# Projected-tile epilogue in the attention loop: evacuation from PSUM bank 7 and the residual add moved onto the vector engine, with the semaphores rewired

A Trainium2 kernel in raw Bass, reviewed for correctness before it was run.

## The reference

~~~python
import numpy as np
import jax
import jax.numpy as jnp
def _softmax(x, axis=-1):
    return jax.nn.softmax(x, axis=axis)
def _gelu(x):
    return jax.nn.gelu(x, approximate=True)
def _silu(x):
    return jax.nn.silu(x)
def _sigmoid(x):
    return jax.nn.sigmoid(x)
def _layernorm(x, axis=-1, eps=1e-05):
    m = jnp.mean(x, axis=axis, keepdims=True)
    v = jnp.var(x, axis=axis, keepdims=True)
    return (x - m) / jnp.sqrt(v + eps)
def _scatter_add(tgt, idx, src, axis=0):
    return tgt.at[idx].add(src)
def _segment_sum(src, seg, n):
    return jax.ops.segment_sum(src, seg, n)
kernel_name = 'mk_prb_d1_jaxref_r4_186c12'
def setup_inputs(seed: int=0):
    np.random.seed(seed)
    _w = jnp.asarray
    def _L0_attn_setup():
        import jax, jax.numpy as jnp
        import numpy as np
        B, N, DIM, H = (2, 512, 256, 16)
        DH = DIM // H
        SCALE = DH ** (-0.5)
        def _rotary_emb(n, d, dtype):
            inv_freq = 1.0 / 10000.0 ** (jnp.arange(0, d, 2, dtype=jnp.float32) / d)
            freqs = jnp.outer(jnp.arange(n, dtype=jnp.float32), inv_freq)
            return jnp.concatenate([freqs, freqs], axis=-1).astype(dtype)
        def _rotate_half(x):
            x1, x2 = jnp.split(x, 2, axis=-1)
            return jnp.concatenate([-x2, x1], axis=-1)
        def _apply_rotary(freqs, t):
            return t * jnp.cos(freqs) + _rotate_half(t) * jnp.sin(freqs)
        key = jax.random.key(seed)
        ks = jax.random.split(key, 4)
        x = jax.random.normal(ks[0], (B, N, DIM), dtype=jnp.float32)
        Wq = jax.random.normal(ks[1], (DIM, DIM), dtype=jnp.float32) * DIM ** (-0.5)
        Wkv = jax.random.normal(ks[2], (DIM, DIM), dtype=jnp.float32) * DIM ** (-0.5)
        Wout = jax.random.normal(ks[3], (DIM, DIM), dtype=jnp.float32) * DIM ** (-0.5)
        bout = jnp.zeros((DIM,), dtype=jnp.float32)
        return {'x': x, 'Wq': Wq, 'Wkv': Wkv, 'Wout': Wout, 'bout': bout}
    _L0_attn_in = _L0_attn_setup()
    def _L0_ffn_setup():
        import jax, jax.numpy as jnp
        import numpy as np
        DIM = 256
        HIDDEN = 768
        SCALE = 1.0 / 127.0
        def _dequant(w_int, dtype):
            return w_int.astype(dtype) * jnp.asarray(SCALE, dtype)
        key = jax.random.key(seed)
        k_x, k_g, k_u, k_d = jax.random.split(key, 4)
        x = jax.random.normal(k_x, (4, 512, DIM), dtype=jnp.float32)
        w_gate = jax.random.randint(k_g, (HIDDEN, DIM), -127, 128, dtype=jnp.int32)
        w_up = jax.random.randint(k_u, (HIDDEN, DIM), -127, 128, dtype=jnp.int32)
        w_down = jax.random.randint(k_d, (DIM, HIDDEN), -127, 128, dtype=jnp.int32)
        return {'x': x, 'w_gate': w_gate, 'w_up': w_up, 'w_down': w_down}
    _L0_ffn_in = _L0_ffn_setup()
    _d = {'L0_attn_x': _L0_attn_in['x'], 'L0_attn_Wq': _L0_attn_in['Wq'], 'L0_attn_Wkv': _L0_attn_in['Wkv'], 'L0_attn_Wout': _L0_attn_in['Wout'], 'L0_attn_bout': _L0_attn_in['bout'], 'L0_ffn_w_gate': _L0_ffn_in['w_gate'], 'L0_ffn_w_up': _L0_ffn_in['w_up'], 'L0_ffn_w_down': _L0_ffn_in['w_down']}
    _x0 = _d['L0_attn_x']
    _d['L0_attn_x'] = jax.random.normal(jax.random.fold_in(jax.random.key(seed), 1), (4, 1024, 256), dtype=_x0.dtype)
    del _x0
    return _d
def reference(L0_attn_x, L0_attn_Wq, L0_attn_Wkv, L0_attn_Wout, L0_attn_bout, L0_ffn_w_gate, L0_ffn_w_up, L0_ffn_w_down):
    def _L0_attn_ref(x, Wq, Wkv, Wout, bout):
        import jax, jax.numpy as jnp
        import numpy as np
        B, N, DIM, H = (2, 512, 256, 16)
        DH = DIM // H
        SCALE = DH ** (-0.5)
        def _rotary_emb(n, d, dtype):
            inv_freq = 1.0 / 10000.0 ** (jnp.arange(0, d, 2, dtype=jnp.float32) / d)
            freqs = jnp.outer(jnp.arange(n, dtype=jnp.float32), inv_freq)
            return jnp.concatenate([freqs, freqs], axis=-1).astype(dtype)
        def _rotate_half(x):
            x1, x2 = jnp.split(x, 2, axis=-1)
            return jnp.concatenate([-x2, x1], axis=-1)
        def _apply_rotary(freqs, t):
            return t * jnp.cos(freqs) + _rotate_half(t) * jnp.sin(freqs)
        b, n, dim = x.shape
        q = x @ Wq
        kv = x @ Wkv
        split = lambda t: t.reshape(b, n, H, DH).transpose(0, 2, 1, 3).reshape(b * H, n, DH)
        q, kv = (split(q), split(kv))
        freqs = _rotary_emb(n, DH, x.dtype)[None]
        q = _apply_rotary(freqs, q)
        kv = _apply_rotary(freqs, kv)
        q = q * SCALE
        att = jnp.einsum('bmd,bnd->bmn', q, kv)
        attn = jax.nn.softmax(att, axis=-1)
        out = jnp.einsum('bij,bjd->bid', attn, kv)
        out = out.reshape(b, H, n, DH).transpose(0, 2, 1, 3).reshape(b, n, dim)
        return out @ Wout + bout
    def _L0_ffn_ref(x, w_gate, w_up, w_down):
        import jax, jax.numpy as jnp
        import numpy as np
        DIM = 256
        HIDDEN = 768
        SCALE = 1.0 / 127.0
        def _dequant(w_int, dtype):
            return w_int.astype(dtype) * jnp.asarray(SCALE, dtype)
        wg = _dequant(w_gate, x.dtype)
        wu = _dequant(w_up, x.dtype)
        wd = _dequant(w_down, x.dtype)
        gate = jnp.einsum('bsd,hd->bsh', x, wg)
        up = jnp.einsum('bsd,hd->bsh', x, wu)
        h = jax.nn.silu(gate) * up
        return jnp.einsum('bsh,dh->bsd', h, wd)
    x = L0_attn_x
    xn = _layernorm(x, axis=-1)
    x = x + _L0_attn_ref(xn, L0_attn_Wq, L0_attn_Wkv, L0_attn_Wout, L0_attn_bout) + _L0_ffn_ref(xn, L0_ffn_w_gate, L0_ffn_w_up, L0_ffn_w_down)
    return x
_drawn_inputs = setup_inputs
def setup_inputs(seed=0):
    import zlib
    import numpy as np
    out = dict(_drawn_inputs(seed))
    spreads = {'L0_attn_bout': (0.0, 0.8)}
    factors = {'L0_attn_Wq': 8.0, 'L0_attn_Wkv': 8.0, 'L0_attn_Wout': 8.0}
    for name, (base, spread) in spreads.items():
        noise = np.random.default_rng([zlib.crc32(name.encode()), seed]).standard_normal(out[name].shape)
        drawn = base * np.exp(spread * noise) if base else spread * noise
        out[name] = jnp.asarray(drawn.astype(out[name].dtype))
    for name, factor in factors.items():
        out[name] = (out[name] * factor).astype(out[name].dtype)
    return out
~~~

## The kernel before

This version passed the check below.

Parts that the change does not touch are left out, as marked.

~~~python
from contextlib import ExitStack
import numpy as np
import concourse.bass as bass
from concourse import mybir
ALU = mybir.AluOpType
ACT = mybir.ActivationFunctionType
AX = mybir.AxisListType
F32 = mybir.dt.float32
BF16 = mybir.dt.bfloat16
FP16 = mybir.dt.float16
I32 = mybir.dt.int32
P = 128
BATCH, SEQ, DIM = 4, 1024, 256
HEADS, DH = 16, 16
HIDDEN = 768
EPS = 1e-5
DEQUANT = 1.0 / 127.0
H_SCALE = 0.25
CHUNK = 512
CT = CHUNK // P
CPB = SEQ // CHUNK
BT = SEQ // P
NCHUNK = BATCH * CPB
KD = DIM // P
KH = HIDDEN // P
HG = HEADS * DH // P
HPG = P // DH
PAIRS = BATCH * HEADS // 2
PPB = HEADS // 2
RING = 4
STEPS = BT
NPART = 2
PROD = 3 * DH
MPARTS = 3
ROWS = PROD + MPARTS
HEAD_ROWS = 64
M_UNIT = (2.0 ** 15, 2.0 ** 5, 1.0)
MAXES = 2 * BT
LEAD = 12
T_AT = 6
INV_AT = 4
COPY_O_AT = 1
TILE_SLOT = 3
FIRST_SLOT = 2
FIRST = FIRST_SLOT * STEPS + 1
TURNS = PAIRS // RING - 1
LAG = 10
TILES_FROM = (LAG - FIRST_SLOT) // RING
LAST = FIRST_SLOT + TURNS * RING
CREDIT = 2
QH = SEQ // CHUNK
PER_STEP = 2 * QH
PBUF = 4
TURN_INDEX = PER_STEP * T_AT + 2
PER_PAIR = PER_STEP * STEPS + 1
WHOLE = None
TILE_VALUES = {5: (0, WHOLE), 6: (1, 0), 7: (1, 1), 8: (2, 0), 9: (2, 1), 10: (3, 0), 11: (3, 1), 12: (4, WHOLE),
               13: (5, 0), 14: (5, 1), 15: (6, 0), 16: (6, 1), 17: (7, 0), 18: (7, 1)}
PLAIN_VALUES = {4: (0, 0), 5: (0, 1), 6: (1, 0), 7: (1, 1), 8: (2, 0), 9: (2, 1), 10: (3, 0), 11: (3, 1),
                12: (4, 0), 13: (4, 1), 14: (5, WHOLE), 15: (6, 0), 16: (6, 1), 17: (7, 0), 18: (7, 1)}
LOOP_TILES = PAIRS - LAG
BACK_ROWS = P - 2 * DH
LATE_AT = {6: 22, 11: 23}
FRONT_AT = {0: 2, 1: 3, 2: 4, 4: 5, 7: 6, 8: 7, 13: 0, 14: 1}
PLAIN = NCHUNK - 2
GATE_BANKS = (6, 0, 2, 6, 0, 2)
GATE_BANKS_6 = (0, 2, 0, 2, 4, 6)
GATE_BANKS_7 = (4, 4, 6, 4, 6, 4)
def build(nc, x, w_q, w_kv, w_out, b_out, w_gate, w_up, w_down, rope, ident, out):
    xt = x.rearrange("b (t p) d -> b p t d", p=P)
    out_t = out.rearrange("b (t p) d -> b p t d", p=P)
    parts_d = nc.dram_tensor("parts_d", [2, BATCH * HEADS, NPART * DH, SEQ], FP16).ap()
    o_d = nc.dram_tensor("o_d", [BATCH, HG, P, SEQ], F32).ap()
    o_heads = o_d.rearrange("b g (h d) (q n) -> (b g h) d q n", d=DH, q=QH)
    inv_d = nc.dram_tensor("inv_d", [BATCH * HEADS, SEQ], F32).ap()
    inv_groups = inv_d.rearrange("(b g h) n -> b g h n", g=HG, h=HPG)
    with ExitStack() as ctx:
        def sb(name, shape, dt):
            return ctx.enter_context(nc.sbuf_tensor(name, shape, dt))
        def sem(name):
            return ctx.enter_context(nc.semaphore(name))
# ... lines 82 to 156 left out
        ilast = [carve(HG * CHUNK, F32, "p (g n) -> p g n", side, g=HG) for _ in range(2)]
        rlast = carve(BT * DIM, F32, "p (t d) -> p t d", side, t=BT)
        recip = carve(CT * PER_STEP, F32, "p (c j) -> p c j", side, c=CT)
        onorm = carve(CHUNK, F32, None, side)
        assert used[0] <= side.shape[1]
        ps = ctx.enter_context(nc.psum_tensor("ps", [P, 8, CHUNK], F32))
# ... lines 163 to 206 left out
        mparts_set = sem("mparts_set")
        stacks_in = [sem(f"stacks_in{i}") for i in range(RING)]
        max_scores = sem("max_scores")
        max_done = sem("max_done")
        rowmax_done = sem("rowmax_done")
        msplit = sem("msplit")
        msplit_done = sem("msplit_done")
        mturned = sem("mturned")
        mrows_done = sem("mrows_done")
        m_in = [sem(f"m_in{i}") for i in range(RING)]
        scores_done = sem("scores_done")
        exp_done = sem("exp_done")
        v_staged = sem("v_staged")
        pv_done = sem("pv_done")
        o_copied = sem("o_copied")
        o_stored = [sem(f"o_stored{i}") for i in range(2)]
        inv_done = sem("inv_done")
        inv_stored = [sem(f"inv_stored{i}") for i in range(2)]
        tile_in = [sem(f"tile_in{i}") for i in range(2)]
        divided = sem("divided")
        wout_done = sem("wout_done")
        wout_copied = sem("wout_copied")
        late_done = sem("late_done")
        res_done = sem("res_done")
        res_free = [sem(f"res_free{i}") for i in range(2)]
        front_in = sem("front_in")
        back_in = sem("back_in")
        front_divided = sem("front_divided")
        back_divided = sem("back_divided")
        wlast_set = sem("wlast_set")
        wlast_in = sem("wlast_in")
        sums_turned = sem("sums_turned")
        inverted = sem("inverted")
        spread = sem("spread")
        normed = sem("normed")
        last_done = sem("last_done")
        last_res = sem("last_res")
        last_stored = sem("last_stored")
        block = ctx.enter_context(nc.Block())
        def bank_proj(c, t):
            return ps[:, t if c < NCHUNK - 1 else 4 + t, :]
        def first_gate_bank(c, j):
            return (GATE_BANKS if c < PLAIN else GATE_BANKS_6 if c == PLAIN else GATE_BANKS_7)[j]
        def bank_gate(c, j):
            return ps[:, first_gate_bank(c, j), :]
        def bank_up(c, j):
            return ps[:, first_gate_bank(c, j) + 1, :]
        def bank_x(c, k):
            return ps[:, (4 if c < NCHUNK - 1 else 6) + k, :]
        def bank_turn(c, g):
            return ps[:, g if c == PLAIN else 4 + g, :]
        def bank_down(c, t):
            if c < PLAIN:
                return ps[:, 4 + t // 2, (t % 2) * DIM:(t % 2 + 1) * DIM]
            return ps[:, (6 if c == PLAIN else 4) + t % 2, 0:DIM]
        def ring_index(ls, j):
            kt = ls % STEPS
            n = PER_STEP * kt + j
            return n + (n >= TURN_INDEX)
        def score_bank(ls, j):
# ... lines 267 to 272 left out
        def _(sp):
            def store_chunk(b, s):
                c = b * CPB + s
                for g in range(4):
                    sp.wait_ge(lo_done, 4 * c + g + 1)
                    for k in range(NPART):
                        dst = parts_d[g // HG, bass.ds((b * HG + g % HG) * HPG, HPG), k * DH:(k + 1) * DH,
                                      s * CHUNK:(s + 1) * CHUNK]
                        sp.dma_start(dst, parts[g][:, k, :]).then_inc(parts_stored[g], 16)
            def load_pair(p, ring):
                for a in range(2):
                    top = HEAD_ROWS * a
                    q = parts_d[0, bass.ds(2 * p + a, 1), :, :].rearrange("o r n -> (o r) n")
                    k = parts_d[1, bass.ds(2 * p + a, 1), :, :].rearrange("o r n -> (o r) n")
                    for tile, first, part in ((qs, 0, q[0:DH, :]), (qs, DH, q), (ks, 0, k), (ks, 2 * DH, k[0:DH, :])):
                        n = part.shape[0]
                        sp.dma_start(tile[ring][top + first:top + first + n, :], part).then_inc(stacks_in[ring], 16)
            def load_mrows(p, slot):
                sp.wait_ge(mrows_done, p + 1)
# ... lines 292 to 318 left out
            def store_res(b, t, n, k):
                if isinstance(n, int) and n >= LOOP_TILES:
                    sp.wait_ge(late_done, n - LOOP_TILES + 1)
                else:
                    sp.wait_ge(res_done, n + 1)
                sp.dma_start(out_t[bass.ds(b, 1), :, bass.ds(t, 1), :].rearrange("o p t d -> p (o t d)"),
                             res[k]).then_inc(res_free[k], 16)
            def load_x(c):
                sp.dma_start(x_all[:, c * CT:(c + 1) * CT, :],
                             xt[c // CPB][:, c % CPB * CT:(c % CPB + 1) * CT, :]).then_inc(x_in[c], 16)
            load_x(0)
            sp.dma_start(identf[:, :], ident).then_inc(ident_in, 16)
            sp.dma_start(wqkv[:, :, 0:DIM], w_q.rearrange("(k p) n -> p k n", p=P)).then_inc(wqkv_in, 16)
            sp.dma_start(wqkv[:, :, DIM:], w_kv.rearrange("(k p) n -> p k n", p=P)).then_inc(wqkv_in, 16)
            load_x(1)
            sp.dma_start(rope_sb[:, :, :, :, :], rope).then_inc(rope_in, 16)
            sp.dma_start(int_g, w_gate.rearrange("(k p) n -> p k n", p=P)).then_inc(ints_in[0], 16)
            sp.dma_start(int_u, w_up.rearrange("(k p) n -> p k n", p=P)).then_inc(ints_in[1], 16)
            sp.dma_start(bias[:, :], b_out.rearrange("(o n) -> o n", o=1).to_broadcast((P, DIM))).then_inc(bias_in, 16)
            load_x(2)
            sp.dma_start(int_d, w_down.rearrange("(k p) n -> p k n", p=P)).then_inc(ints_in[2], 16)
            for c in range(3, NCHUNK):
                load_x(c)
            for g in range(HG):
                sp.dma_start(wo[:, g, :], w_out[g * P:(g + 1) * P, :]).then_inc(res_free[g], 16)
            sp.wait_ge(wlast_set, 1)
            for j in range(PER_STEP):
# ... lines 346 to 362 left out
            load_mrows(0, 0)
            def slot(p, j, load, rows, tiles):
                for b, t, n, k in tiles:
                    sp.wait_ge(divided, CREDIT + n - 1)
                    if n is tiles[0][2]:
                        m = (j + 1) % 2
# ... lines 369 to 406 left out
            p = PAIRS - 1
            sp.wait_ge(divided, CREDIT + p - LAG - 1)
            load_tile(*tile_of(p - LAG)[0:2], (p - LAG) % 2)
            sp.wait_ge(divided, CREDIT + p - LAG)
            load_tile(*tile_of(p - LAG + 1)[0:2], (p - LAG + 1) % 2)
            store_o(p - 1, p - 1)
            sp.wait_ge(divided, CREDIT + p - LAG + 1)
            load_tile(*tile_of(p - LAG + 2)[0:2], (p - LAG + 2) % 2)
            store_inv(p - 1, p - 1)
# ... lines 416 to 426 left out
            for k in range(2):
                sp.wait_ge(res_free[k], 16 * (1 + (BATCH - 1) * BT // 2))
        @block.tensor
        def _(pe):
            def turn_x(c):
# ... lines 432 to 436 left out
                for k in range(KD):
                    for t in range(CT):
                        mm = pe.transpose(bank_x(c, k)[:, t * P:(t + 1) * P], xn[:, t, k * P:(k + 1) * P], identf[:, :])
                        if c + k + t == 0:
                            mm.then_inc(wout_done, CREDIT)
                    mm.then_inc(xT_ready, 1)
            def project(c):
# ... lines 444 to 454 left out
            def gate_up(c, j):
# ... lines 456 to 483 left out
                for which, w, bank, done in ((0, wg, bank_gate(c, j), gate_done), (1, wu, bank_up(c, j), up_done)):
                    n = 0
                    for k in range(KD):
                        for xp in (xh[c % 2], xl[c % 2]):
                            mm = pe.matmul(bank, w[:, k, j * P:(j + 1) * P], xp[:, k, :],
                                           start=(n == 0), stop=(n == 2 * KD - 1))
                            n += 1
                    mm.then_inc(done, 1)
            def turn_qk(c):
                pe.wait_ge(rope_done, CT * (c + 1))
# ... lines 494 to 520 left out
            pe.wait_ge(wmax_done, 2)
            pe.matmul(ps[:, 7, 0:2], onesf[:, :], wmax[:, :], start=True, stop=True).then_inc(wsum_done, 1)
            for c in range(PLAIN):
                project(c)
# ... lines 525 to 543 left out
            def turn_max(p, slot_of, before=None):
                pe.wait_ge(msplit_done, p + 1)
                if before is not None:
                    pe.wait_ge(exp_done, before)
                pe.transpose(ps[:, turn_bank, 0:P // 2].bitcast(FP16), mparts[slot_of % 2][:, :], identh[:, :]
                             ).then_inc(mturned, 1)
            def scores(turn, ls, half, turned_here=True):
                p = turn * RING + ls // STEPS
                ring = (ls // STEPS) % RING
                kt = ls % STEPS
                if kt == 0 and half == 0:
                    pe.wait_ge(m_in[ring], 32 * (turn + ls // (RING * STEPS) + 1))
                last = ring_index(ls, 2 * half + 1) - 3
                if turned_here and TURN_INDEX in (last - 1, last):
                    pe.wait_ge(mrows_done, p + 2)
                tiles = last + 1 - (last >= TURN_INDEX)
                if not isinstance(turn, int) or turn or ls // STEPS or tiles > 0:
                    pe.wait_ge(exp_done, PER_STEP * STEPS * p + tiles)
                for a in range(2):
                    top = HEAD_ROWS * a
                    mm = pe.matmul(ps[:, score_bank(ls, 2 * half + a), :], ks[ring][top:top + ROWS, kt * P:(kt + 1) * P],
                                   qs[ring][top:top + ROWS, half * CHUNK:(half + 1) * CHUNK], start=True, stop=True)
                mm.then_inc(scores_done, 1)
            def values(p, pl, kt, part, tile=None):
                if kt == 0:
                    pe.wait_ge(v_staged, p + 1)
                    pe.wait_ge(o_copied, p)
                    if tile:
                        pe.wait_ge(wout_copied, tile[0] + 1)
                if part in (WHOLE, 0):
                    pe.wait_ge(exp_done, PER_STEP * (STEPS * p + kt + 1))
                cols = slice(0, CHUNK) if part is WHOLE else slice(part * CHUNK // 2, (part + 1) * CHUNK // 2)
                last = part in (WHOLE, 1)
                for j in range(PER_STEP):
                    mm = pe.matmul(ps[32 * j:32 * j + 32, 7, cols], vstage[pl % 2][:, j % 2, kt, :],
                                   probs[PER_STEP * (kt % PBUF) + j][:, cols], start=(kt == 0 and part in (WHOLE, 0)),
                                   stop=(kt == STEPS - 1 and last))
                if last:
                    mm.then_inc(pv_done, 1)
            def maxima(turn, m, h):
                pl, kt = m // STEPS, m % STEPS
                p, ring, k = turn * RING + pl, pl % RING, 2 * kt + h
                n = MAXES * p + k
                if k == 0:
                    pe.wait_ge(stacks_in[ring], 16 * 8 * (turn + pl // RING + 1))
                if not isinstance(n, int) or n >= 2:
                    pe.wait_ge(max_done, n - 1)
                for a in range(2):
                    top = HEAD_ROWS * a
                    mm = pe.matmul(ps[:, 2 * h + a, :], qs[ring][top:top + PROD, kt * P:(kt + 1) * P],
                                   ks[ring][top:top + PROD, h * CHUNK:(h + 1) * CHUNK], start=True, stop=True)
                mm.then_inc(max_scores, 1)
            def project_tile(n, k, bank):
                pe.wait_ge(divided, CREDIT + n + 1)
                for g in range(HG):
                    mm = pe.matmul(ps[:, bank, 0:DIM], atile[k][:, g, :], wo[:, g, :], start=(g == 0), stop=(g == HG - 1))
                mm.then_inc(wout_done, 1)
            def last_out(t):
                return ps[:, t // 2, (t % 2) * DIM:(t % 2 + 1) * DIM]
            def project_front(t):
                if t == 0:
                    pe.wait_ge(late_done, (BATCH - 1) * BT - LOOP_TILES)
                pe.matmul(last_out(t), olast[t // CT][:, 0, t % CT * P:(t % CT + 1) * P], wo[:, 0, :],
                          start=(t % 2 == 0), stop=False)
            def project_back(t):
                pe.matmul(last_out(t), olast[t // CT][0:BACK_ROWS, 1, t % CT * P:(t % CT + 1) * P], wo[0:BACK_ROWS, 1, :],
                          start=False, stop=False)
            def step(turn, ls, last_turn=False, tile=None):
                pl = ls // STEPS
                p = turn * RING + pl
                m = ls + LEAD
                more = not last_turn or m < RING * STEPS
                for half in range(2):
                    slot = 2 * (ls % STEPS) + half
                    scores(turn, ls, half, not last_turn or pl + 1 < RING)
                    block = (TILE_VALUES if tile else PLAIN_VALUES).get(slot)
                    of, pair = p, pl
                    if block is None and not (isinstance(p, int) and p == 0):
                        block, of, pair = PLAIN_VALUES.get(slot + 2 * STEPS), p - 1, pl - 1
                    long = (tile and slot == TILE_SLOT) or (block and block[1] is WHOLE)
                    if more and long:
                        maxima(turn, m, half)
                    if tile and slot == TILE_SLOT:
                        pe.wait_ge(o_copied, p)
                        project_tile(*tile, 7)
                    if block:
                        values(of, pair, *block, tile)
                    if last_turn and pl + 1 == RING:
                        if slot == 0:
                            pe.wait_ge(max_done, MAXES * PAIRS)
                            pe.wait_ge(front_divided, CPB)
                        if slot in LATE_AT:
                            n = LATE_AT[slot]
                            pe.wait_ge(late_done, n - LOOP_TILES)
                            project_tile(n, n % 2, 0)
                        if slot in FRONT_AT:
                            project_front(FRONT_AT[slot])
                    if slot == 2 * T_AT and (not last_turn or pl + 1 < RING):
                        turn_max(p + 1, pl + 1, PER_STEP * (STEPS * p + T_AT))
                    if more and not long:
# ... lines 644 to 731 left out
        def _(act):
# ... lines 733 to 744 left out
            def copy_x(c):
                for k in range(KD):
                    act.wait_ge(xT_ready, KD * c + k + 1)
                    if c and k == 0:
                        act.wait_ge(proj_done, CT * c)
                        act.wait_ge(xl_ready, KD * c)
                    act.activation(xnT[:, k, :], bank_x(c, k), ACT.Copy).then_inc(xT_copied, 1)
                    act.activation(xh[c % 2][:, k, :], bank_x(c, k), ACT.Copy).then_inc(xT_copied, 1)
            def silu(c, j):
                act.wait_ge(gate_done, KH * c + j + 1)
                act.wait_ge(hid_done, KH * c + max(j - 1, 0))
                act.activation(gact[j % 2][:, :], bank_gate(c, j), ACT.Silu, scale=DEQUANT).then_inc(silu_done, 1)
            def high(c, j):
                if j == 0:
                    act.wait_ge(down_done, CT * c)
                act.wait_ge(hid_done, KH * c + j + 1)
                act.activation(hh[:, j, :], hid[j % 3][:, :], ACT.Copy).then_inc(hh_done, 1)
            def high_qk(c):
                if c == 0:
                    act.wait_ge(wud_ready, 2)
                for g in range(4):
                    act.wait_ge(turned, 4 * c + g + 1)
                    act.wait_ge(parts_stored[g], 16 * NPART * c)
                    act.activation(parts[g][:, 0, :], bank_turn(c, g), ACT.Copy).then_inc(hi_done, 1)
            roots(0, CT)
            normalise(0)
# ... lines 771 to 806 left out
            silu(d, 0)
            high(c, KH - 1)
            for j in range(1, KH):
                high(d, j - 1)
                silu(d, j)
            high(d, KH - 1)
            def exps(turn, ls, tile=None, last_turn=False):
                p = turn * RING + ls // STEPS
                kt = ls % STEPS
                s = turn * RING * STEPS + ls
                for j in range(PER_STEP):
                    if j == 0 and not (isinstance(s, int) and s < PBUF):
                        act.wait_ge(pv_done, s - PBUF + 1)
                    if j % 2 == 0:
                        act.wait_ge(scores_done, QH * s + j // 2 + 1)
                    act.activation(probs[PER_STEP * (kt % PBUF) + j], ps[:, score_bank(ls, j), :], ACT.Exp
                                   ).then_inc(exp_done, 1)
                    if j == 0 and kt == COPY_O_AT and not (isinstance(p, int) and p == 0):
                        copy_o(p - 1, ls // STEPS - 1, turn)
                    if j == 1 and kt == T_AT and (not last_turn or ls // STEPS + 1 < RING):
                        rows(p + 1, ls // STEPS + 1, turn)
                    if tile and j == 0 and kt == (TILE_SLOT + 1) // 2:
                        copy_tile(*tile)
            def copy_o(p, slot, turn):
                act.wait_ge(pv_done, STEPS * (p + 1))
                if not (isinstance(p, int) and p < 2):
                    act.wait_ge(o_stored[slot % 2], 16 * (PER_STEP + 1) * (turn * (RING // 2) + slot // 2))
                act.activation(osb[slot % 2], ps[:, 7, :], ACT.Copy).then_inc(o_copied, 1)
            def rows(p, slot, turn):
                act.wait_ge(mturned, p + 1)
                if not (isinstance(p, int) and p < 2):
                    act.wait_ge(m_in[(slot - 2) % RING], 32 * (turn + (slot - 2) // RING + 1))
                n = MPARTS * MAXES
                act.activation(mrows[slot % 2][:, :], ps[0:n, turn_bank, 0:P // 2].bitcast(FP16), ACT.Copy
                               ).then_inc(mrows_done, 1)
            def copy_tile(n, k):
                act.wait_ge(wout_done, CREDIT + n + 1)
                act.wait_ge(res_free[k], 16 * ((n - k) // 2 + 1))
                act.activation(res[k], ps[:, 7, 0:DIM], ACT.Copy).then_inc(wout_copied, 1)
            rows(0, 0, 0)
            act.wait_ge(y_done, CT * NCHUNK)
            for g in range(4):
                act.wait_ge(parts_stored[g], 16 * NPART * NCHUNK)
            for ls in range(FIRST):
                exps(0, ls)
            for i in range(TILES_FROM):
                for ls in range(FIRST, FIRST + RING * STEPS):
                    exps(i, ls)
            for i in range(TURNS - TILES_FROM):
                for ls in range(FIRST, FIRST + RING * STEPS):
                    exps(i + TILES_FROM, ls, loop_tile(i, ls))
            for ls in range(FIRST, RING * STEPS):
                n = LAST - LAG + ls // STEPS - FIRST_SLOT
                exps(TURNS, ls, (n, n % 2), True)
            copy_o(PAIRS - 1, RING - 1, TURNS)
        @block.vector
        def _(dve):
            dve.memset(epsb[:, :], EPS).then_inc(var_done, 1)
            def moments(first, n):
                for t in range(first, first + n):
                    if t % CT == 0:
                        dve.wait_ge(x_in[t // CT], 16)
                    dve.bn_stats(stats[:, t, :], x_all[:, t, :]).then_inc(stats_done, 1)
                    if t > first:
                        dve.wait_ge(stats_done, t)
# ... lines 872 to 894 left out
            def rotated(c, t):
# ... lines 896 to 898 left out
                dve.wait_ge(rope_read, CT * c + t + 1)
                dve.tensor_tensor(qk[:, t, :], rope_a[t % 2], rope_b[t % 2], ALU.add).then_inc(rope_done, 1)
            def low_x(c):
                for k in range(KD):
# ... lines 903 to 917 left out
            def add_ffn(c, t):
                dve.wait_ge(down_done, CT * c + (t // 2 * 2 + 2 if c < PLAIN else t + 1))
                if t == 0:
                    dve.wait_ge(biased, CT * (c + 1))
# ... lines 922 to 932 left out
            def balance():
# ... lines 934 to 936 left out
                dve.wait_ge(wsum_done, 1)
                dve.tensor_scalar(wsum[:, :], ps[:, 7, 0:2], 1e-30, None, ALU.max).then_inc(wsum_done, 1)
                dve.wait_ge(wsum_done, 2)
                dve.reciprocal(ratio[:, 0:1], wsum[:, 0:1]).then_inc(wsum_done, 1)
# ... lines 941 to 987 left out
            low_qk(NCHUNK - 1)
            def maxima(turn, m, h):
                pl, kt = m // STEPS, m % STEPS
                k = 2 * kt + h
                p = turn * RING + pl
                n = MAXES * p + k
                dve.wait_ge(max_scores, n + 1)
                dve.tensor_reduce(negmax[pl % 2][:, h, :, kt], ps[:, 2 * h:2 * h + 2, :],
                                  AX.X, ALU.max, negate=True).then_inc(max_done, 1)
                if k == 0 and not (isinstance(p, int) and p == 0):
                    combine(p - 1, pl - 1)
            def combine(p, pl):
                if not (isinstance(p, int) and p < 2):
                    dve.wait_ge(msplit_done, p - 1)
                dve.wait_ge(max_done, MAXES * (p + 1))
                dve.tensor_tensor(rowmax[pl % 2][:, :, :], negmax[pl % 2][:, 0, :, :], negmax[pl % 2][:, 1, :, :],
                                  ALU.min).then_inc(rowmax_done, 1)
            def invert(p, slot):
                dve.wait_ge(o_stored[slot % 2], 16 * (PER_STEP + 1) * pairs_before(p, slot))
                if not isinstance(p, int) or p >= 2:
                    dve.wait_ge(inv_stored[slot % 2], 16 * QH * (pairs_before(p, slot) - 1))
                dve.reciprocal(invs[slot % 2], sums[slot % 2]).then_inc(inv_done, 1)
            def pairs_before(p, slot):
                return (p - slot % 2) // 2 + 1
            def step(turn, ls, last_turn=False):
                m = ls + LEAD
                q = ls // STEPS
                if not last_turn or m < RING * STEPS:
                    maxima(turn, m, 0)
                    maxima(turn, m, 1)
                if last_turn and m == RING * STEPS:
                    combine(PAIRS - 1, RING - 1)
                if ls % STEPS == INV_AT and (q or not isinstance(turn, int)) and not (last_turn and q == RING - 1):
                    invert(turn * RING + q - 1, q - 1)
            def unit(n):
                maxima(0, n // 2, n % 2)
            c, d = PLAIN, NCHUNK - 1
            gated(c, 3)
            unit(0)
            gated(c, 4)
            unit(1)
            gated(c, 5)
            unit(2)
            unit(3)
            gated(d, 0)
            unit(4)
            for t in range(CT):
                add_ffn(c, t)
                unit(5 + t)
            gated(d, 1)
            unit(9)
            gated(d, 2)
# ... lines 1040 to 1048 left out
            unit(16)
            unit(17)
            unit(18)
            for t in range(CT):
                add_ffn(d, t)
                unit(19 + t)
            for n in range(19 + CT, 2 * LEAD):
                unit(n)
            for ls in range(FIRST):
                step(0, ls)
            for i in range(TURNS):
                for ls in range(FIRST, FIRST + RING * STEPS):
                    step(i, ls)
            for ls in range(FIRST, RING * STEPS):
                step(TURNS, ls, True)
            def divide_last(g, landed, done):
                rows = P if g == 0 else BACK_ROWS
                dve.wait_ge(landed, 16 * 2 * CPB)
                for k in range(CPB):
                    dve.tensor_tensor(olast[k][0:rows, g, :], olast[k][0:rows, g, :], ilast[k][0:rows, g, :], ALU.mult
                                      ).then_inc(done, 1)
            def add_late(n):
                dve.wait_ge(wout_done, CREDIT + n + 1)
                dve.wait_ge(res_free[n % 2], 16 * (n // 2 + 1))
                dve.tensor_tensor(res[n % 2], ps[:, 0, 0:DIM], x_all[:, n, :], ALU.add).then_inc(late_done, 1)
            divide_last(0, front_in, front_divided)
            invert(PAIRS - 2, RING - 2)
            for n in range(LOOP_TILES, (BATCH - 1) * BT):
                add_late(n)
            divide_last(1, back_in, back_divided)
            dve.wait_ge(sums_turned, 1)
            dve.reciprocal(recip, ps[:, 4, 0:CT * PER_STEP].rearrange("p (c j) -> p c j", c=CT)).then_inc(inverted, 1)
            dve.wait_ge(spread, 1)
            dve.tensor_tensor(onorm, osb[(PAIRS - 1) % 2], ps[:, 5, :], ALU.mult).then_inc(normed, 1)
            for t in range(BT):
                dve.wait_ge(last_done, t // 2 + 1)
                dve.tensor_tensor(rlast[:, t, :], ps[:, t // 2, (t % 2) * DIM:(t % 2 + 1) * DIM],
                                  x_all[:, (BATCH - 1) * BT + t, :], ALU.add).then_inc(last_res, 1)
        @block.gpsimd
        def _(pool):
            pool.memset(onesf[:, :], 1.0).then_inc(ones_set, 1)
            for k in range(MPARTS):
                if k:
                    pool.wait_ge(units_set, k)
                pool.memset(unit_rows[0:MPARTS - k, :], M_UNIT[MPARTS - 1 - k]).then_inc(units_set, 1)
            for k, unit in enumerate((1.0 / M_UNIT[0], M_UNIT[0], 1.0 / M_UNIT[1], M_UNIT[1])):
                pool.memset(munit[:, k, :, :], unit)
            pool.memset(wlast[:, :], 0.0).then_inc(wlast_set, 1)
            for i in range(2):
                ins = pool.memset(mparts[i][:, :], 0.0)
            ins.then_inc(divided, CREDIT)
            pool.wait_ge(divided, CREDIT)
            for w, of, i in ((wu, int_u, 1), (wd, int_d, 2)):
                pool.wait_ge(ints_in[i], 16)
# ... lines 1103 to 1109 left out
            def keep_values(c):
                pool.wait_ge(rope_done, CT * (c + 1))
                pool.tensor_copy(v_all[:, c * CT:(c + 1) * CT, :], qk[:, :, DIM:2 * DIM]).then_inc(v_kept, 1)
            def add_bias(c):
                pool.wait_ge(xn_ready, c + 1)
                for t in range(CT):
                    row = x_all[:, c * CT + t, :]
                    pool.tensor_tensor(row, row, bias[:, :], ALU.add).then_inc(biased, 1)
            for c in range(PLAIN):
                add_bias(c)
# ... lines 1120 to 1132 left out
            def stage_values(p, batch, slot, pair):
                for a in range(2):
                    src = v_all[:, bass.ds(batch * BT, BT), bass.ds(pair * 2 * DH + a * DH, DH)]
                    ins = pool.tensor_copy(vstage[slot % 2][:, a, :, 0:DH], src)
                ins.then_inc(v_staged, 1)
            def split_max(p, slot):
                pool.wait_ge(rowmax_done, p + 1)
                if not (isinstance(p, int) and p < 2):
                    pool.wait_ge(mturned, p - 1)
                rm = rowmax[slot % 2][:, :, :]
# ... lines 1143 to 1148 left out
                pool.tensor_tensor(mrest[:, :, :], rm, mwhole[:, :, :], ALU.subtract).then_inc(msplit, 1)
                pool.wait_ge(msplit, n + 3)
                pool.tensor_tensor(mp[:, :, 1, :], mrest[:, :, :], munit[:, 2, :, :], ALU.mult).then_inc(msplit, 1)
                pool.wait_ge(msplit, n + 4)
                pool.tensor_tensor(mwhole[:, :, :], mp[:, :, 1, :], munit[:, 3, :, :], ALU.mult).then_inc(msplit, 1)
                pool.wait_ge(msplit, n + 5)
                pool.tensor_tensor(mp[:, :, 2, :], mrest[:, :, :], mwhole[:, :, :], ALU.subtract).then_inc(msplit_done, 1)
            split_max(0, 0)
            pool.wait_ge(y_done, CT * NCHUNK)
            for g in range(4):
                pool.wait_ge(parts_stored[g], 16 * NPART * NCHUNK)
            for i in range(2):
                for a in range(2):
                    pool.tensor_copy(vstage[i][:, a, :, DH:2 * DH], scale[:, 1:2].unsqueeze(2).to_broadcast((P, BT, DH))
                                     ).then_inc(ones_set, 1)
            pool.wait_ge(ones_set, 5)
            stage_values(0, 0, 0, 0)
            def divide(n, k):
                pool.wait_ge(tile_in[k], 16 * (1 + HG) * ((n - k) // 2 + 1))
                pool.wait_ge(wout_done, CREDIT + n - 1)
                pool.tensor_tensor(atile[k], otile[k], itile[k], ALU.mult).then_inc(divided, 1)
            def add_tile(n, k, row):
                pool.wait_ge(wout_copied, n + 1)
                pool.tensor_tensor(res[k], res[k], x_all[:, bass.ds(row, 1), :].rearrange("p o d -> p (o d)"), ALU.add
                                   ).then_inc(res_done, 1)
            def slot(turn, j, tiles):
                for tile in tiles:
                    divide(*tile)
                for tile in tiles:
                    if not isinstance(tile[0], int) or tile[0] < LOOP_TILES:
                        add_tile(*tile, tile[0])
                q = j + 1
                p = turn * RING + q
                if isinstance(p, int) and p >= PAIRS:
                    return
                split_max(p, q)
                pool.wait_ge(pv_done, STEPS * (p - 1))
                stage_values(p, p // PPB, q, p % PPB)
            for j in range(FIRST_SLOT):
                slot(0, j, [])
            for i in range(TILES_FROM):
                for j in range(FIRST_SLOT, FIRST_SLOT + RING):
                    slot(i, j, [])
            for i in range(TURNS - TILES_FROM):
                for j in range(RING):
                    slot(i + TILES_FROM, FIRST_SLOT + j, [(i * RING + j, j % 2)])
            for j in range(FIRST_SLOT, RING):
                n = LAST - LAG + j - FIRST_SLOT
                slot(TURNS, j, [(n, n % 2)])
            for n in range(LOOP_TILES, (BATCH - 1) * BT):
                divide(n, n % 2)
def rotary_tables():
# ... lines 1201 to 1209 left out
def kernel(L0_attn_x, L0_attn_Wq, L0_attn_Wkv, L0_attn_Wout, L0_attn_bout,
# ... lines 1211 to 1227 left out
    for name, a in laid_out.items():
        a = np.ascontiguousarray(a)
        arrays[f"{name}_dram"] = a
        args.append(nc.dram_tensor(f"{name}_dram", a.shape, mybir.dt.from_np(a.dtype), kind="ExternalInput").ap())
    args.append(nc.dram_tensor("out_dram", (BATCH, SEQ, DIM), F32, kind="ExternalOutput").ap())
# ... lines 1233 to 1236 left out
~~~

## The change

Each projected output tile of the loop used to be copied from PSUM bank 7 by the scalar engine, then added to its residual row by GpSimd in a second pass over `res`. The change does both in one vector-engine `tensor_tensor`, reading PSUM and `x_all` and writing `res`. This takes work off the scalar engine, which is busy with the exponentials, and off GpSimd. `wout_copied` disappears, `res_done` now both frees bank 7 and releases the store, and one `add_tile` helper serves the loop tiles and the two late tiles.

~~~diff
--- before.py
+++ after.py
@@ -224,9 +224,8 @@
         inv_stored = [sem(f"inv_stored{i}") for i in range(2)]
         tile_in = [sem(f"tile_in{i}") for i in range(2)]
         divided = sem("divided")
         wout_done = sem("wout_done")
-        wout_copied = sem("wout_copied")
         late_done = sem("late_done")
         res_done = sem("res_done")
         res_free = [sem(f"res_free{i}") for i in range(2)]
         front_in = sem("front_in")
@@ -568,9 +567,9 @@
                 if kt == 0:
                     pe.wait_ge(v_staged, p + 1)
                     pe.wait_ge(o_copied, p)
                     if tile:
-                        pe.wait_ge(wout_copied, tile[0] + 1)
+                        pe.wait_ge(res_done, tile[0] + 1)
                 if part in (WHOLE, 0):
                     pe.wait_ge(exp_done, PER_STEP * (STEPS * p + kt + 1))
                 cols = slice(0, CHUNK) if part is WHOLE else slice(part * CHUNK // 2, (part + 1) * CHUNK // 2)
                 last = part in (WHOLE, 1)
@@ -824,10 +823,8 @@
                     if j == 0 and kt == COPY_O_AT and not (isinstance(p, int) and p == 0):
                         copy_o(p - 1, ls // STEPS - 1, turn)
                     if j == 1 and kt == T_AT and (not last_turn or ls // STEPS + 1 < RING):
                         rows(p + 1, ls // STEPS + 1, turn)
-                    if tile and j == 0 and kt == (TILE_SLOT + 1) // 2:
-                        copy_tile(*tile)
             def copy_o(p, slot, turn):
                 act.wait_ge(pv_done, STEPS * (p + 1))
                 if not (isinstance(p, int) and p < 2):
                     act.wait_ge(o_stored[slot % 2], 16 * (PER_STEP + 1) * (turn * (RING // 2) + slot // 2))
@@ -838,12 +835,8 @@
                     act.wait_ge(m_in[(slot - 2) % RING], 32 * (turn + (slot - 2) // RING + 1))
                 n = MPARTS * MAXES
                 act.activation(mrows[slot % 2][:, :], ps[0:n, turn_bank, 0:P // 2].bitcast(FP16), ACT.Copy
                                ).then_inc(mrows_done, 1)
-            def copy_tile(n, k):
-                act.wait_ge(wout_done, CREDIT + n + 1)
-                act.wait_ge(res_free[k], 16 * ((n - k) // 2 + 1))
-                act.activation(res[k], ps[:, 7, 0:DIM], ACT.Copy).then_inc(wout_copied, 1)
             rows(0, 0, 0)
             act.wait_ge(y_done, CT * NCHUNK)
             for g in range(4):
                 act.wait_ge(parts_stored[g], 16 * NPART * NCHUNK)
@@ -1008,14 +1001,22 @@
                     dve.wait_ge(inv_stored[slot % 2], 16 * QH * (pairs_before(p, slot) - 1))
                 dve.reciprocal(invs[slot % 2], sums[slot % 2]).then_inc(inv_done, 1)
             def pairs_before(p, slot):
                 return (p - slot % 2) // 2 + 1
+            def add_tile(n):
+                bank, done = (7, res_done) if n < LOOP_TILES else (0, late_done)
+                dve.wait_ge(wout_done, CREDIT + n + 1)
+                dve.wait_ge(res_free[n % 2], 16 * (n // 2 + 1))
+                dve.tensor_tensor(res[n % 2], ps[:, bank, 0:DIM], x_all[:, n, :], ALU.add).then_inc(done, 1)
             def step(turn, ls, last_turn=False):
                 m = ls + LEAD
                 q = ls // STEPS
                 if not last_turn or m < RING * STEPS:
                     maxima(turn, m, 0)
                     maxima(turn, m, 1)
+                p = turn * RING + q
+                if ls % STEPS == TILE_SLOT // 2 and LAG <= p:
+                    add_tile(p - LAG)
                 if last_turn and m == RING * STEPS:
                     combine(PAIRS - 1, RING - 1)
                 if ls % STEPS == INV_AT and (q or not isinstance(turn, int)) and not (last_turn and q == RING - 1):
                     invert(turn * RING + q - 1, q - 1)
@@ -1066,16 +1067,12 @@
                 dve.wait_ge(landed, 16 * 2 * CPB)
                 for k in range(CPB):
                     dve.tensor_tensor(olast[k][0:rows, g, :], olast[k][0:rows, g, :], ilast[k][0:rows, g, :], ALU.mult
                                       ).then_inc(done, 1)
-            def add_late(n):
-                dve.wait_ge(wout_done, CREDIT + n + 1)
-                dve.wait_ge(res_free[n % 2], 16 * (n // 2 + 1))
-                dve.tensor_tensor(res[n % 2], ps[:, 0, 0:DIM], x_all[:, n, :], ALU.add).then_inc(late_done, 1)
             divide_last(0, front_in, front_divided)
             invert(PAIRS - 2, RING - 2)
             for n in range(LOOP_TILES, (BATCH - 1) * BT):
-                add_late(n)
+                add_tile(n)
             divide_last(1, back_in, back_divided)
             dve.wait_ge(sums_turned, 1)
             dve.reciprocal(recip, ps[:, 4, 0:CT * PER_STEP].rearrange("p (c j) -> p c j", c=CT)).then_inc(inverted, 1)
             dve.wait_ge(spread, 1)
@@ -1166,18 +1163,11 @@
             def divide(n, k):
                 pool.wait_ge(tile_in[k], 16 * (1 + HG) * ((n - k) // 2 + 1))
                 pool.wait_ge(wout_done, CREDIT + n - 1)
                 pool.tensor_tensor(atile[k], otile[k], itile[k], ALU.mult).then_inc(divided, 1)
-            def add_tile(n, k, row):
-                pool.wait_ge(wout_copied, n + 1)
-                pool.tensor_tensor(res[k], res[k], x_all[:, bass.ds(row, 1), :].rearrange("p o d -> p (o d)"), ALU.add
-                                   ).then_inc(res_done, 1)
             def slot(turn, j, tiles):
                 for tile in tiles:
                     divide(*tile)
-                for tile in tiles:
-                    if not isinstance(tile[0], int) or tile[0] < LOOP_TILES:
-                        add_tile(*tile, tile[0])
                 q = j + 1
                 p = turn * RING + q
                 if isinstance(p, int) and p >= PAIRS:
                     return
~~~

## The check

The check is the build for the chip, then a run in the instruction-level simulator with its race detector on. The run must end, and the outputs must be finite and agree with the reference within bounds. The ways it can end:

A. it passes
B. a data race: two accesses to the same memory (SBUF, PSUM or DRAM) that nothing orders, a PSUM bank conflict among them
C. a semaphore race: a wait that different increments can meet, or an increment or clear that is not ordered with a wait and can change what the wait sees
D. deadlock or hang: instructions wait on each other for ever, whether the build finds the cycle, the simulator stops, or the run times out
E. NaN or inf turns up in an output or on the way
F. wrong values: finite, but they differ from the reference by more than the check allows
G. a read of memory that was never written or still holds another tile's data, or an access out of bounds
H. the build refuses the kernel: no space, an operand or instruction that the hardware rules do not allow, or a check of the builder such as low-precision accumulation
I. the chip stops the program with an error

## The review, before the run

**Trip counts.** `add_tile(p - LAG)` runs when `ls % STEPS == 1` and `p >= 10`. Turn 2 gives `ls` = 17, 25, 33, 41, so tiles 0 to 3. Turns 3 to 6 give tiles 4 to 19. The last turn gives tile 20 at `ls` = 17 and tile 21 at `ls` = 25. That is 22 tiles, equal to `LOOP_TILES`. Tiles 22 and 23 follow with bank 0 and `late_done`, as before.

**Bank 7.**
- The tensor engine writes the tile after `pe.wait_ge(o_copied, p)`, so `copy_o(p-1)` has finished.
- The vector engine reads after `wout_done >= CREDIT + n + 1`.
- The next writer, `values` with `kt == 0`, waits for `res_done >= n + 1`. Safe.

**`res`.** The vector write waits for `res_free[n % 2] >= 16 * (n // 2 + 1)`, the old threshold. The store waits for `res_done`. Safe, with one DMA in flight per semaphore.

**`x_all`.** GpSimd waited for all of `y_done` before its divides. `divided`, then `wout_done`, carry that order to the vector engine. Safe.

**GpSimd without the `wout_copied` wait.** `divide`, `split_max` and `stage_values` keep their own waits on `tile_in`, `wout_done`, `rowmax_done`, `mturned` and `pv_done`. Safe.

**Operands.** There is one PSUM input, one SBUF input and an fp32 result, the form `add_late` already used. Numerics are unchanged.

**Steady-state blocking of the vector engine.** The vector queue is in order, so `add_tile(n)` now holds back everything behind it. In a middle pair, the tensor engine issues slot 3's `maxima` before `project_tile`. The maxima of slots 4 and 5 need `max_done` only through units that the vector engine finishes before `add_tile`. No cycle there.

**The last pair, p = 31 (least trust).** This pair has an extra tensor-engine wait at slot 0:

`pe.wait_ge(front_divided, CPB)`

It needs `front_divided` >= 2. The only increments come from `divide_last(0, front_in, front_divided)`. The vector engine reaches that call only after the loop `for ls in range(FIRST, RING * STEPS): step(TURNS, ls, True)` ends.

Before the change, the vector steps for `ls` = 24 to 31 were empty: `m = ls + 12` is past 32, `combine` ran at `ls` = 20, and `invert` is skipped for `q == RING - 1`. The vector engine could therefore run ahead to `divide_last(0, ...)` and release slot 0.

Now the step at `ls` = 25 has p = 7*4 + 3 = 31 and calls `add_tile(21)`. It waits for `wout_done >= 2 + 21 + 1 = 24`. The 24th count is `project_tile(21)`, issued by the tensor engine at slot 3 of the same pair, behind the slot 0 wait.

The cycle is:
- The tensor engine at pair 31, slot 0 waits for `front_divided` = 2, which is still 0.
- The increments are in `divide_last(0, ...)`, queued on the vector engine behind `add_tile(21)`.
- `add_tile(21)` waits for `wout_done` = 24, which stands at 23.
- That increment is in slot 3 on the tensor engine, behind slot 0.

No third engine can break it, since `front_divided` comes only from the vector engine and `wout_done` only from the tensor engine. The scalar engine then stalls on `scores_done` for the second half of step 24. `copy_o(30)`, the late tiles and the last batch never happen.

Tile 20 is safe: pair 30 has no `front_divided` wait. The old scalar-engine copy was safe because nothing behind it in that queue fed slot 0. A repair would put `divide_last(0, ...)` before `add_tile(21)` on the vector engine, or move the `front_divided` wait behind slot 3.

No race appears earlier in the run that would be reported first.

Chances: A 3%, B 2%, C 1%, D 91%, E 0.5%, F 0.5%, G 0.5%, H 1%, I 0.5%.

Forecast: D

## The result

The version deadlocked.

~~~text
DeadlockException: Deadlock detected!
simulate(): machine quiescent with 42 timeline(s) still parked — deadlock:
  core 0 I-1000: parked on SemWait { wait: SyncWait { sync_type: semaphore, id: 176, ant_name: Some("o_copied"), wait_mode: sem_ge_imm, wait_value: Some(31), wait_reg: None }, receive_overhead_ns: 0 }
  core 0 I-10258: parked on SemWait { wait: SyncWait { sync_type: semaphore, id: 172, ant_name: Some("scores_done"), wait_mode: sem_ge_imm, wait_value: Some(498), wait_reg: None }, receive_overhead_ns: 8 }
  core 0 I-10259: parked on DeviceAcquire { device: Engine { engine: Activation, component: WAIT_STAGE }, role: OTHER, parts: DeviceParts { mask: 65535, mode: 0 } }
  core 0 I-10261: parked on DeviceAcquire { device: Engine { engine: Activation, component: WAIT_STAGE }, role: OTHER, parts: DeviceParts { mask: 65535, mode: 0 } }
  core 0 I-12411: parked on SemWait { wait: SyncWait { sync_type: semaphore, id: 185, ant_name: Some("wout_done"), wait_mode: sem_ge_imm, wait_value: Some(24), wait_reg: None }, receive_overhead_ns: 11 }
  core 0 I-13218: parked on SemWait { wait: SyncWait { sync_type: semaphore, id: 183, ant_name: Some("tile_in1"), wait_mode: sem_ge_imm, wait_value: Some(576), wait_reg: None }, receive_overhead_ns: 8 }
  core 0 I-7682: parked on DeviceAcquire { device: Engine { engine: PE, component: WAIT_STAGE }, role: OTHER, parts: DeviceParts { mask: 65535, mode: 0 } }
  core 0 I-7682: parked on SemWait { wait: SyncWait { sync_type: semaphore, id: 192, ant_name: Some("front_divided"), wait_mode: sem_ge_imm, wait_value: Some(2), wait_reg: None }, receive_overhead_ns: 29 }
  core 0 I-7684: parked on DeviceAcquire { device: Engine { engine: PE, component: WAIT_STAGE }, role: OTHER, parts: DeviceParts { mask: 65535, mode: 0 } }
  core 0 I-7685: parked on DeviceAcquire { device: Engine { engine: PE, component: WAIT_STAGE }, role: OTHER, parts: DeviceParts { mask: 65535, mode: 0 } }
  core 0 I-7687: parked on DeviceAcquire { device: Engine { engine: PE, component: WAIT_STAGE }, role: OTHER, parts: DeviceParts { mask: 65535, mode: 0 } }
  core 0 I-7688: parked on DeviceAcquire { device: Engine { engine: PE, component: WAIT_STAGE }, role: OTHER, parts: DeviceParts { mask: 65535, mode: 0 } }
  core 0 I-7689: parked on DeviceAcquire { device: Engine { engine: PE, component: WAIT_STAGE }, role: OTHER, parts: DeviceParts { mask: 65535, mode: 0 } }
  core 0 I-7690: parked on DeviceAcquire { device: Engine { engine: PE, component: WAIT_STAGE }, role: OTHER, parts: DeviceParts { mask: 65535, mode: 0 } }
[cut]
~~~

## The repair

A later version passed the same check. Against the failing version:

~~~diff
--- before.py
+++ after.py
@@ -996,30 +996,38 @@
                 dve.tensor_tensor(rowmax[pl % 2][:, :, :], negmax[pl % 2][:, 0, :, :], negmax[pl % 2][:, 1, :, :],
                                   ALU.min).then_inc(rowmax_done, 1)
             def invert(p, slot):
                 dve.wait_ge(o_stored[slot % 2], 16 * (PER_STEP + 1) * pairs_before(p, slot))
                 if not isinstance(p, int) or p >= 2:
                     dve.wait_ge(inv_stored[slot % 2], 16 * QH * (pairs_before(p, slot) - 1))
                 dve.reciprocal(invs[slot % 2], sums[slot % 2]).then_inc(inv_done, 1)
             def pairs_before(p, slot):
                 return (p - slot % 2) // 2 + 1
+            def divide_last(g, landed, done):
+                rows = P if g == 0 else BACK_ROWS
+                dve.wait_ge(landed, 16 * 2 * CPB)
+                for k in range(CPB):
+                    dve.tensor_tensor(olast[k][0:rows, g, :], olast[k][0:rows, g, :], ilast[k][0:rows, g, :], ALU.mult
+                                      ).then_inc(done, 1)
             def add_tile(n):
                 bank, done = (7, res_done) if n < LOOP_TILES else (0, late_done)
                 dve.wait_ge(wout_done, CREDIT + n + 1)
                 dve.wait_ge(res_free[n % 2], 16 * (n // 2 + 1))
                 dve.tensor_tensor(res[n % 2], ps[:, bank, 0:DIM], x_all[:, n, :], ALU.add).then_inc(done, 1)
             def step(turn, ls, last_turn=False):
                 m = ls + LEAD
                 q = ls // STEPS
                 if not last_turn or m < RING * STEPS:
                     maxima(turn, m, 0)
                     maxima(turn, m, 1)
                 p = turn * RING + q
+                if p + 1 == PAIRS and ls % STEPS == 0:
+                    divide_last(0, front_in, front_divided)
                 if ls % STEPS == TILE_SLOT // 2 and LAG <= p:
                     add_tile(p - LAG)
                 if last_turn and m == RING * STEPS:
                     combine(PAIRS - 1, RING - 1)
                 if ls % STEPS == INV_AT and (q or not isinstance(turn, int)) and not (last_turn and q == RING - 1):
                     invert(turn * RING + q - 1, q - 1)
             def unit(n):
                 maxima(0, n // 2, n % 2)
             c, d = PLAIN, NCHUNK - 1
@@ -1056,25 +1064,18 @@
             for n in range(19 + CT, 2 * LEAD):
                 unit(n)
             for ls in range(FIRST):
                 step(0, ls)
             for i in range(TURNS):
                 for ls in range(FIRST, FIRST + RING * STEPS):
                     step(i, ls)
             for ls in range(FIRST, RING * STEPS):
                 step(TURNS, ls, True)
-            def divide_last(g, landed, done):
-                rows = P if g == 0 else BACK_ROWS
-                dve.wait_ge(landed, 16 * 2 * CPB)
-                for k in range(CPB):
-                    dve.tensor_tensor(olast[k][0:rows, g, :], olast[k][0:rows, g, :], ilast[k][0:rows, g, :], ALU.mult
-                                      ).then_inc(done, 1)
-            divide_last(0, front_in, front_divided)
             invert(PAIRS - 2, RING - 2)
             for n in range(LOOP_TILES, (BATCH - 1) * BT):
                 add_tile(n)
             divide_last(1, back_in, back_divided)
             dve.wait_ge(sums_turned, 1)
             dve.reciprocal(recip, ps[:, 4, 0:CT * PER_STEP].rearrange("p (c j) -> p c j", c=CT)).then_inc(inverted, 1)
             dve.wait_ge(spread, 1)
             dve.tensor_tensor(onorm, osb[(PAIRS - 1) % 2], ps[:, 5, :], ALU.mult).then_inc(normed, 1)
             for t in range(BT):
~~~

## Which parts matter

Each of these was run through the same check:

- only the part of the repair at lines 1005 to 1005 (from `def add_tile(n):`) of the failing version: deadlocked, as before
- the repair without its part at lines 1017 to 1017 (from `if ls % STEPS == TILE_SLOT // 2 and LAG <= p:`) of the failing version: deadlocked, as before
- the repair without its part at lines 1065 to 1071 (from `def divide_last(g, landed, done):`) of the failing version: failed with a data race ("RaceCondition: Single-core race (core 0) / WRITE(side) without proper synchronization with prior op READ(side) which is PE instruction #4907, but this WRITE is only synchronized with PE instructions through #4904. / Prior Instruction I-7710 :  PE Matmult out=[dt.float32@ps_set+1280:[[4096, 128], [1, 256]]] in=[dt.float32@wo_set:[[512, 128], [1, 256]], dt.float32@side_set+1152:[[8704, 128], [1, 128]]] start_tensor_calc=False stop_tensor_calc=False tile_size=(128, 128) tile_position=(0, 0) ")

## Why

**The fault.** Two in-order instruction streams, tensor and vector, each put a wait ahead of the instruction that the other stream is waiting for.

On the tensor engine, take the last pair, p = 31, in code order. At slot 0 `step` executes `pe.wait_ge(front_divided, CPB)`, with `CPB` = 2. At slot 3 it executes `project_tile(*tile, 7)`, whose last matmul raises `wout_done`. The wait comes first and the increment comes later.

On the vector engine, the failing version calls `add_tile(p - LAG)` inside `step` at `ls % STEPS == TILE_SLOT // 2`, which is 1. In the last turn, `ls` = 25 gives q = 3, p = 31 and tile 21. The only source of `front_divided` is `divide_last(0, front_in, front_divided)`, which stands after the whole `step(TURNS, ls, True)` loop. Again the wait comes first and the increment comes later.

`add_tile(21)` waits for `wout_done` >= 2 + 21 + 1 = 24. The counter starts with `CREDIT` = 2 from the first transpose. Tiles 0 to 20 add 21, which makes 23. The 24th count is the projection of tile 21. So the vector engine waits for slot 3, the tensor engine waits at slot 0 for the vector engine, and neither moves.

**The message.**
- I-7682 waits for `front_divided` 2, and I-12411 waits for `wout_done` 24. These are the two halves of the cycle.
- I-10258 waits for `scores_done` 498. From `QH * s + j // 2 + 1`, this is s = 248 and j = 2. Since 248 = 7 * 32 + 24, it is step 24 of the last turn, second half. The tensor engine issued the first half before the slot 0 wait and never reached the second.
- `o_copied` 31 is what `copy_o(30)` would give. The scalar engine issues it at kt = 1 of pair 31, behind that stall.
- `tile_in1` 576 = 48 * 12 is `divide(23)`. Its load stands after `store_o(p - 1, p - 1)` in the sync engine's queue. That call is `store_o(30)`, which needs `copy_o(30)`; its own body is among the lines left out.

Before the change, the tile wait sat on the scalar engine in `copy_tile`. The vector steps 24 to 31 held no instruction, so the vector engine ran on to `divide_last(0, ...)`.

**The repair.** The guard `if p + 1 == PAIRS and ls % STEPS == 0:` calls `divide_last(0, front_in, front_divided)` at `ls` = 24, one step before `add_tile(21)`. The vector order becomes increment, then wait, and the cycle is gone. The same multiplications still run and the tensor engine's wait is unchanged, so this cures the fault.

The part runs sort the lines.
- The moved definition alone is inert and deadlocks.
- The repair without the new call deadlocks, because `front_divided` is then never raised.
- The repair that keeps lines 1065 to 1071 divides twice, and the detector reports a race. The matmul it names writes ps offset 1280 = 2 * 512 + 256, with `start_tensor_calc=False` and `stop_tensor_calc=False` and with `wo` at its first group. That is `project_front(5)`, reading data that the second division overwrites.

So the early call and the removal of the late call are both needed. The earlier definition is needed because `step` now uses the name before its old place; leaving out only that part was not run.

**Not settled.** The issue of the `front_in` loads lies in lines left out. That they arrive in time for `ls` = 24 rests on the repaired version passing.

## On a chip

A chip would hang too, and the execute would time out. The code alone closes the cycle between the two queues; the Trainium skill's page "PSUM — Partial Sum Buffer" says that the vector engine's queue is strict FIFO and that matmuls start and complete in program order, and its page "Debugging Trainium Hangs" lists an unsatisfiable set of semaphore waits as a cause of hangs.

## The review in hindsight

The forecast was right. The deciding step was to ask what the vector queue holds behind the new wait in the last pair, and to set that beside the tensor engine's slot order: "Now the step at `ls` = 25 has p = 7*4 + 3 = 31 and calls `add_tile(21)`." Listing why steps 24 to 31 had been empty before the change explained why the old version passed. The tool bore out the predicted values: `front_divided` 2, `wout_done` 24, and the scalar engine stalled on the second half of step 24.

One real flaw is the second repair offered: "or move the `front_divided` wait behind slot 3". `FRONT_AT = {0: 2, 1: 3, 2: 4, 4: 5, 7: 6, 8: 7, 13: 0, 14: 1}` places `project_front` at slots 0, 1 and 2. Those matmuls read the `olast` data that `divide_last(0, ...)` writes, so that move alone would put them ahead of the division (not run). The first repair offered is the order that passed.

## What to carry to other kernels

When work with a semaphore wait moves to another engine, list everything behind it in that engine's queue, and check whether anything the awaited engine needs first is among it. Do this for the last trips as well as the steady ones: the vector steps that were empty at the end of this loop had let a later increment run early. When an increment is moved ahead of a wait, remove the old copy of the work too; keeping both here turned the deadlock into a data race.
